# A change to a kernel

A Trainium2 kernel in raw Bass. Each change is traced through the code before it is run; then its result is given, and at the end why.

## The kernel

This version passes the check below. Parts that the changes do not touch are left out, as marked.

~~~python
from contextlib import ExitStack
import concourse.bass as bass
from concourse import mybir
F32 = mybir.dt.float32
F32R = mybir.dt.float32r
U32 = mybir.dt.uint32
I32 = mybir.dt.int32
ALU = mybir.AluOpType
ACT = mybir.ActivationFunctionType
AX_X = mybir.AxisListType.X
P = 128
LN_EPS = 1e-5
RMS_EPS = 1e-6
MASKED = -3.0e38
CHUNK_GROUPS = (6, 6, 6, 6, 6, 2)
BS = 256
SCATTER_GROUPS = 3
TAIL_BLOCKS = 8
GATHER_LAG = 6
RES_AHEAD = 4
FREE = 2
class Plan:
    def __init__(self, NG, NE, GB):
        self.NG = NG
        self.chunks = []
        g = n = 0
        for ng in CHUNK_GROUPS:
            nb = ng * GB * P * 2 // BS + NE - 1
            self.chunks.append((g, ng, n, nb))
            g, n = g + ng, n + nb
        assert g == NG
        self.blocks = n
        self.nb_max = max(c[3] for c in self.chunks)
        self.nt_max = max(c[1] for c in self.chunks) * GB
        self.chunk_of = [c for c, (_, _, _, nb) in enumerate(self.chunks) for _ in range(nb)]
        self.chunk_of_group = [c for c, (_, ng, _, _) in enumerate(self.chunks) for _ in range(ng)]
        self.route, self.scatter, self.avail = {}, {}, []
        free = 0
        for c, (g0, ng, _, _) in enumerate(self.chunks):
            last = g0 + ng - 1
            self.route[last + 1] = c
            it = max(last + 2, free)
            for k in range(0, ng, SCATTER_GROUPS):
                self.scatter[it] = list(range(g0 + k, min(g0 + k + SCATTER_GROUPS, g0 + ng)))
                it += 1
            free = it
            self.avail.append(it)
        self.run, self.it_of = {}, [0] * n
        n, it = 0, 0
        while n < self.blocks:
            ready = sum(c[3] for c, a in zip(self.chunks, self.avail) if a <= it)
            left = ready - n
            later = [a for a in self.avail if a > it]
            if it > NG:
                k = min(left, TAIL_BLOCKS)
            elif later:
                room = [1 if i < NG else FREE for i in range(it, later[0])]
                k = -(-left * room[0] // sum(room))
            else:
                k = left
            self.run[it] = list(range(n, n + k))
            for m in range(n, n + k):
                self.it_of[m] = it
            n, it = n + k, it + 1
        self.front, self.after, self.rest = {}, {}, []
        self.combine, self.res_first, self.res_after = {}, {}, {}
        self.store_after, self.store_end = {}, {}
        last_of = [n0 + nb - 1 for _, _, n0, nb in self.chunks]
        g = 0
        for it in range(NG + 1):
            if g == NG or self.it_of[last_of[self.chunk_of_group[g]]] >= it:
                continue
            u = list(range(GB * g, GB * g + GB))
            self.combine[it] = self.res_first[it] = [g]
            if it < NG:
                self.front[it], u = u[:2], u[2:]
            blocks = self.run[it]
            for k, n in enumerate(blocks[1:]):
                now = -(-len(u) // (len(blocks) - 1 - k))
                self.after[n], u = u[:now], u[now:]
            self.store_end[it] = [g]
            g += 1
        u = GB * g
        for n in [m for m in range(self.blocks) if self.it_of[m] > NG]:
            rate = 2 if n > last_of[-2] else 1
            for _ in range(rate):
                if u < GB * NG and n >= last_of[self.chunk_of_group[u // GB]] + GATHER_LAG:
                    self.after.setdefault(n, []).append(u)
                    u += 1
        self.rest = list(range(u, GB * NG))
        block_of = {u: n for n in self.after for u in self.after[n]}
        end = self.blocks - 1
        loaded_at = 0
        for h in range(g, NG):
            first = block_of.get(GB * h, end)
            self.combine.setdefault(self.it_of[first], []).append(h)
            loaded_at = max(loaded_at, first - RES_AHEAD, *[n for n in self.store_after if h - 4 in self.store_after[n]])
            if GB * h - 13 in self.rest:
                loaded_at = None
            if loaded_at is not None:
                self.res_after.setdefault(loaded_at, []).append(h)
            else:
                loaded_at = end
            if GB * h + GB - 1 in block_of and block_of[GB * h + GB - 1] < end:
                self.store_after.setdefault(block_of[GB * h + GB - 1] + 1, []).append(h)
        self.iterations = it_end = self.it_of[end] + 1
        stored = [h for n in self.store_after for h in self.store_after[n]]
        self.store_last = [h for h in range(g, NG) if h not in stored]
        self.res_last = [h for h in range(g, NG) if h not in [x for n in self.res_after for x in self.res_after[n]]]
    def row_of(self, n):
        _, _, n0, nb = self.chunks[self.chunk_of[n]]
        k = n - n0
        even = (nb + 1 - n0 % 2) // 2
        if n % 2 == 0:
            return n0 + (k // 2 if n0 % 2 == 0 else (k - 1) // 2)
        return n0 + even + (k // 2 if n0 % 2 else (k - 1) // 2)
    def halves(self, c):
        _, _, n0, nb = self.chunks[c]
        return (nb + 1 - n0 % 2) // 2
    def at(self, table, it):
        return table.get(it, [])
    def late_out(self, it):
        before = self.at(self.run, it - 1)
        return before[-1] if before and it <= self.NG else None
    def turned_first(self, it):
        return [m for m in self.at(self.run, it)
                if m < 2 or self.avail[self.chunk_of[m]] > self.it_of[m - 2]]
    def turned_after(self, n):
        m = n + 2
        return m if m < self.blocks and self.avail[self.chunk_of[m]] <= self.it_of[n] else None
    def turned_in(self, m):
        return self.it_of[m] if m in self.turned_first(self.it_of[m]) else self.it_of[m - 2]
    def rows_first(self, it):
        return [m for m in range(self.blocks) if self.avail[self.chunk_of[m]] == it
                and (m < 2 or self.turned_in(m - 2) < it)]
    def rows_after(self, m):
        k = m + 2
        return k if k < self.blocks and self.avail[self.chunk_of[k]] <= self.turned_in(m) else None
    def first_weights(self, it):
        return [m for m in range(self.blocks) if self.avail[self.chunk_of[m]] == it
                and (m < 2 or self.it_of[m - 2] < it)]
    def first_weights_after(self, n):
        k = n + 2
        return k if k < self.blocks and self.avail[self.chunk_of[k]] <= self.it_of[n] else None
    def out_in(self, n):
        it = self.it_of[n]
        if self.at(self.run, it)[-1] == n:
            if it < self.NG:
                return it + 1
            return self.it_of[n + 1] if n + 1 < self.blocks else it
        return it
    def second_weights(self, it):
        return [m for m in range(self.blocks) if self.avail[self.chunk_of[m]] == it
                and (m < 2 or self.out_in(m - 2) < it)]
    def second_weights_after(self, n):
        k = n + 2
        return k if k < self.blocks and self.avail[self.chunk_of[k]] <= self.out_in(n) else None
    def outs_after(self, n):
        it = self.it_of[n]
        o = []
        if n > 0 and self.out_in(n - 1) == it and self.late_out(it) != n - 1:
            o.append(n - 1)
        if n == self.blocks - 1:
            o.append(n)
        return o
def gnn_moe_kernel(nc, x, adj, eps, W1, b1, rms_w, W2, b2, router_w, w1, eb1, w2, eb2, out):
    NB, N, D = x.shape
    H = W1.shape[1]
    NE = router_w.shape[0]
    GB = 4
    T = GB * N
    NG = NB // GB
    KC = D // P
    NJ = H // P
    NA = 3
    BT = BS // P
    assert (N, D, T, KC, BT) == (P, 256, 512, 2, 2)
    plan = Plan(NG, NE, GB)
    NBLK, NTM, NBM = plan.blocks, plan.nt_max, plan.nb_max
    ROWS_MAX = NBM * BS
    EXPERT_MAX = -(-NTM * P // BS)
    xs_dram = [nc.dram_tensor(f"xs{i}", [ROWS_MAX, D], F32, kind="Internal").ap() for i in range(2)]
    ys_dram = [nc.dram_tensor(f"ys{i}", [ROWS_MAX, D], F32, kind="Internal").ap() for i in range(2)]
    x2_dram = nc.dram_tensor("x2d", [NG, P, GB * D], F32, kind="Internal").ap()
    xn2_dram = nc.dram_tensor("xn2d", [NG, P, GB * D], F32, kind="Internal").ap()
    w1_dram = nc.dram_tensor("w1d", [NE, P, 2 * KC * D], F32, kind="Internal").ap()
    w2_dram = nc.dram_tensor("w2d", [NE, P, 2 * KC * D], F32, kind="Internal").ap()
    b2_dram = nc.dram_tensor("b2d", [NE, P, D], F32, kind="Internal").ap()
    with ExitStack() as ctx:
        def sb(name, shape, dt=F32):
            return ctx.enter_context(nc.sbuf_tensor(name, shape, dt))
# ... lines 192 to 196 left out
        before = sb("before", [P, P], F32R)
# ... lines 198 to 206 left out
        ROWS = 2 * NJ + 2 * KC * NE
# ... lines 208 to 283 left out
        def bank(name):
            return ctx.enter_context(nc.psum_tensor(name, [P, 512], F32))
        A = [bank("A0"), bank("A1")]
        O = [bank("O0"), bank("O1")]
        X = [bank("X0"), bank("X1")]
        F = [bank("F0"), bank("F1")]
        S = {}
        def sem(name):
            S[name] = ctx.enter_context(nc.semaphore("s_" + name))
# ... lines 293 to 309 left out
        CONST = 9 + 2 * len(chunk_tiles)
        RA, RA_GAP = 13, 11
        RC, RC_SLOT = 31, 20
        SMALL = 16 * 6
        def J(g, j):
            return g * NJ + j + 1
        def K(g, c):
            return g * KC + c + 1
        def uses(k, ring):
            return k // ring + 1
        def scattered(c):
            last = plan.chunks[c][0] + plan.chunks[c][1]
            return [16 * 2 * GB * len([g for g in range(last) if g % 3 == s]) for s in range(3)]
        def block_rows(dram, n):
            c = plan.chunk_of[n]
            k = plan.row_of(n) - plan.chunks[c][2]
            return dram[c % 2][k * BS:(k + 1) * BS, :].rearrange("(p t) d -> p t d", p=P)
        def burst(it):
            return len(plan.at(plan.run, it)) >= 4
        def out_bank(n):
            it = plan.out_in(n)
            last = plan.at(plan.run, min(it, NG))[-1]
            return (last - n) % 2
        block = ctx.enter_context(nc.Block())
        @block.sync
        def _(sp):
            def load_x(g):
                sp.dma_start(x_in[:, g % 3, :, :], x[g * GB:(g + 1) * GB, :, :].rearrange("b n d -> n b d")).then_inc(S[f"xl{g % 3}"], 16)
            def load_adj(g):
                sp.dma_start(adj_in[:, g % 2, :, :], adj[g * GB:(g + 1) * GB, :, :].rearrange("b n m -> n b m")).then_inc(S[f"adj{g % 2}"], 16)
            def chunk_rows(n):
                for s, v in enumerate(scattered(plan.chunk_of[n])):
                    sp.wait_ge(S[f"sc{s}"], v)
            def load_rows(n):
                if n >= 2:
                    sp.wait_ge(S["bT"], n - 1)
                sp.dma_start(xb[:, n % 2, :, :], block_rows(xs_dram, n)).then_inc(S[f"rows{n % 2}"], 16)
            known = {}
            def know(n):
                if n is None or n in known:
                    return
                c = plan.chunk_of[n]
                if n < plan.chunks[c][2] + 2:
                    sp.wait_ge(S["rc"], RC * (c + 1))
                v = sp.value_load(load_no[0:1, plan.row_of(n):plan.row_of(n) + 1], min_val=0, max_val=2 * NE - 1)
                known[n] = v % NE, v < NE
            def load_first(n):
                know(n)
                e, new = known[n]
                if n >= 2:
                    sp.wait_ge(S["bH"], n - 1)
                sp.dma_start(w1_in[:, n % 2, :, :, :].rearrange("p s k f -> p (s k f)").bitcast(F32).unsqueeze(1),
                             w1_dram[bass.ds(e, 1), :, :].rearrange("e p f -> p e f"), cond=new).then_inc(S[f"w1_{n % 2}"], 16)
            def load_second(n):
                know(n)
                e, new = known[n]
                if n >= 2:
                    sp.wait_ge(S["bY"], n - 1)
                sp.dma_start(w2_in[:, n % 2, :, :, :].rearrange("p s k f -> p (s k f)").bitcast(F32).unsqueeze(1),
                             w2_dram[bass.ds(e, 1), :, :].rearrange("e p f -> p e f"), cond=new).then_inc(S[f"w2_{n % 2}"], 16)
            def load_bias(n):
                know(n)
                e, new = known[n]
                if n >= 2:
                    sp.wait_ge(S["yb"], n - 1)
                sp.dma_start(b2_in[:, n % 2, :].unsqueeze(1),
                             b2_dram[bass.ds(e, 1), :, :].rearrange("e p f -> p e f"), cond=new).then_inc(S[f"b2_{n % 2}"], 16)
            def store_block(n):
                c = plan.chunk_of[n]
                if c >= 2 and n == plan.chunks[c][2]:
                    g_end = plan.chunks[c - 2][0] + plan.chunks[c - 2][1]
                    sp.wait_ge(S["sum"], g_end * GB)
                sp.wait_ge(S["yb"], n + 1)
                sp.dma_start(block_rows(ys_dram, n), yb[:, n % 2, :, :]).then_inc(S[f"ys{n % 2}"], 16)
                m = plan.second_weights_after(n)
                if m is not None:
                    load_bias(m)
            def after_out(n):
                m = plan.second_weights_after(n)
                if m is not None:
                    load_second(m)
            def after_turn(n):
                m = plan.rows_after(n)
                if m is not None:
                    load_rows(m)
            def load_res(g):
                if g >= 4:
                    sp.wait_ge(S[f"out{g % 4}"], 16 * (g // 4))
                sp.wait_ge(S["res_out"], 16 * (g + 1))
                sp.dma_start(res[:, g % 4, :, :], x2_dram[g].rearrange("p (b d) -> p b d", b=GB)).then_inc(S[f"res{g % 4}"], 16)
            def store_group(g):
                sp.wait_ge(S["sum"], GB * (g + 1))
                sp.dma_start(out[g * GB:(g + 1) * GB, :, :].rearrange("b n d -> n b d"), res[:, g % 4, :, :]).then_inc(S[f"out{g % 4}"], 16)
# ... lines 403 to 412 left out
            def load_expert(e):
                sp.dma_start(ew_stage[:, e % 2, 0, :].rearrange("p (k f) -> p k f", k=KC),
                             w1[e].rearrange("(k p) f -> p k f", p=P)).then_inc(S[f"ew{e % 2}"], 16)
                sp.dma_start(ew_stage[:, e % 2, 1, :].rearrange("p (k f) -> p k f", k=KC),
                             w2[e].rearrange("(k p) f -> p k f", p=P)).then_inc(S[f"ew{e % 2}"], 16)
            def store_expert(e):
                sp.wait_ge(S["part"], 2 * e + 1)
                sp.dma_start(w1_dram[e], w1_in[:, e % 2, :, :, :].rearrange("p s k f -> p (s k f)").bitcast(F32)).then_inc(S[f"ew_out{e % 2}"], 16)
                sp.wait_ge(S["part"], 2 * e + 2)
                sp.dma_start(w2_dram[e], w2_in[:, e % 2, :, :, :].rearrange("p s k f -> p (s k f)").bitcast(F32)).then_inc(S[f"ew_out{e % 2}"], 16)
            sp.wait_ge(S["eb2"], 16)
            sp.dma_start(b2_dram.rearrange("e p d -> p e d"), eb2_stage).then_inc(S["eb_out"], 16)
            for it in range(plan.iterations):
# ... lines 426 to 463 left out
                            sp.wait_ge(S[f"ew_out{s}"], 16 * NE)
                        sp.wait_ge(S["eb_out"], 16)
                    load_first(n)
                for n in plan.second_weights(it):
                    load_second(n)
                    load_bias(n)
                for g in plan.at(plan.scatter, it):
                    if g >= 3:
                        sp.wait_ge(S[f"sc{g % 3}"], 128 * (g // 3))
                    if g == 0:
                        for s in range(2):
                            sp.wait_ge(S[f"ew_out{s}"], 16 * NE)
                    sp.wait_ge(S["norm_out"], 16 * (g + 1))
                    sp.dma_start(xst[:, g % 3, :, :], xn2_dram[g].rearrange("p (b d) -> p b d", b=GB)).then_inc(S[f"stg{g % 3}"], 16)
                for n in plan.at(plan.run, it)[:1]:
                    know(plan.first_weights_after(n))
                for n in plan.turned_first(it):
                    after_turn(n)
                for n in plan.at(plan.run, it):
                    m = plan.first_weights_after(n)
                    if m is not None:
                        load_first(m)
                    for o in plan.outs_after(n):
                        after_out(o)
                    m = plan.turned_after(n)
                    if m is not None:
                        after_turn(m)
                    for o in plan.outs_after(n):
                        store_block(o)
                    for g in plan.at(plan.store_after, n):
                        store_group(g)
                    for g in plan.at(plan.res_after, n):
                        load_res(g)
                    if n + 1 in plan.at(plan.run, it):
                        know(plan.first_weights_after(n + 1))
                for g in plan.at(plan.store_end, it):
                    store_group(g)
            for g in plan.store_last:
                store_group(g)
                if g + 4 in plan.res_last:
                    load_res(g + 4)
            for s in range(4):
                sp.wait_ge(S[f"out{s}"], 16 * (NG // 4))
        @block.gpsimd
        def _(pool):
            pool.memset(ident[:, :], 0.0).then_inc(S["const"], 1)
            pool.memset(ones[:, :], 1.0).then_inc(S["const"], 1)
            pool.memset(neg_half[:, :], -0.5).then_inc(S["const"], 1)
            pool.memset(zeros, 0.0).then_inc(S["const"], 1)
            for nt in chunk_tiles:
                pool.memset(first_tile[nt][:, :, :], 1.0).then_inc(S["const"], 1)
            pool.memset(first_expert[:, :], 1.0).then_inc(S["const"], 1)
            pool.iota(rev[:, :], [[-1, NE]], base=NE, channel_multiplier=0, allow_small_or_imprecise_dtypes=True).then_inc(S["const"], 1)
            pool.iota(slots_no[:, :], [[BS, NBM]], base=0, channel_multiplier=0, allow_small_or_imprecise_dtypes=True).then_inc(S["const"], 1)
            pool.wait_ge(S["const"], 7 + len(chunk_tiles))
            pool.affine_select(out=ident[:, :], in_=ident[:, :], compare_op=ALU.not_equal, fill=1.0, base=0,
                               pattern=[[-1, P]], channel_multiplier=1).then_inc(S["const"], 1)
            pool.affine_select(out=diag[:, 1, :], in_=ones[:, :], compare_op=ALU.is_gt, fill=0.0, base=0,
                               pattern=[[1, P]], channel_multiplier=-1).then_inc(S["const"], 1)
            for nt in chunk_tiles:
                pool.memset(first_tile[nt][:, :, 0:1], 0.0).then_inc(S["const"], 1)
            def add_eps(g):
                if g < 2:
                    pool.wait_ge(S["epsI"], 1)
                pool.wait_ge(S[f"adj{g % 2}"], 16 * uses(g, 2))
                pool.tensor_tensor(adj_in[:, g % 2, :, :], adj_in[:, g % 2, :, :],
                                   eps_ident[:, :].unsqueeze(1).broadcast_to([P, GB, N]), ALU.add).then_inc(S["eps"], 1)
            def scatter(g, tiles):
                c = plan.chunk_of_group[g]
                g0 = plan.chunks[c][0]
                if g == g0 and tiles[0] == 0:
                    pool.wait_ge(S["rc"], RC * c + RC_SLOT)
                    if c < 2:
                        pool.wait_ge(S["zero"], 16 * 8)
                    else:
                        pool.wait_ge(S["bT"], plan.chunks[c - 2][2] + plan.chunks[c - 2][3])
                if tiles[0] == 0:
                    pool.wait_ge(S[f"stg{g % 3}"], 16 * uses(g, 3))
                for b in tiles:
                    t = (g - g0) * GB + b
                    for k in range(2):
                        pool.indirect_dma_start(xs_dram[c % 2], bass.IndirectOffsetOnAxis(ap=slot[:, c % 3, t, k:k + 1], axis=0),
                                                xst[:, g % 3, b, :], None).then_inc(S[f"sc{g % 3}"], 16)
            def gather(g):
                c = plan.chunk_of_group[g]
                g0, _, n0, nb = plan.chunks[c]
                if g == g0:
                    for s in range(2):
                        pool.wait_ge(S[f"ys{s}"], 16 * len([n for n in range(n0 + nb) if n % 2 == s]))
                for b in range(GB):
                    u = g * GB + b
                    if u >= 4:
                        pool.wait_ge(S["sum"], u - 3)
                    for k in range(2):
                        pool.indirect_dma_start(yg[:, u % 4, k, :], None, ys_dram[c % 2],
                                                bass.IndirectOffsetOnAxis(ap=slot[:, c % 3, (g - g0) * GB + b, k:k + 1], axis=0)).then_inc(S[f"yg{u % 4}"], 16)
            def body(it):
                q, n = it - 1, it + 1
                if 0 <= q < NG and not burst(q):
                    power_of_sums(q)
                for g, ts in scatter_halves(q)[4 if burst(q) else 2:]:
                    scatter(g, ts)
                if n < NG:
                    if n + 1 < NG:
                        add_eps(n + 1)
                    pool.wait_ge(S["xn"], GB * (n + 1))
                    if n == 0:
                        pool.wait_ge(S["b2_row"], 16)
                    pool.tensor_tensor(x_in[:, n % 3, :, :], x_in[:, n % 3, :, :],
                                       b2_row[:, :].unsqueeze(1).broadcast_to([P, GB, D]), ALU.add).then_inc(S["xb"], 1)
                for g in plan.at(plan.combine, it):
                    gather(g)
                halves = scatter_halves(it)
                for g, ts in halves[:2]:
                    scatter(g, ts)
                if n < NG:
                    pool.wait_ge(S["ms2"], n + 1)
                    pool.tensor_tensor(rrms[:, :], ms[:, 1, :], neg_half[:, :], ALU.pow).then_inc(S["powr"], 1)
                if burst(it):
                    for g, ts in halves[2:4]:
                        scatter(g, ts)
                if n + 1 < NG:
                    power_of_rows(n + 1)
                if 0 <= it < NG and burst(it):
                    power_of_sums(it)
            def scatter_halves(it):
                return [(g, ts) for g in plan.at(plan.scatter, it) for ts in ((0, 1), (2, 3))]
            def power_of_sums(q):
                pool.wait_ge(S["ve2"], q + 1)
                pool.tensor_tensor(rstd[:, 1, :], var_eps[:, 1, :], neg_half[:, :], ALU.pow).then_inc(S["pow2"], 1)
            def power_of_rows(n):
                pool.wait_ge(S["ve1"], n + 1)
                pool.tensor_tensor(rstd[:, 0, :], var_eps[:, 0, :], neg_half[:, :], ALU.pow).then_inc(S["pow1"], 1)
            power_of_rows(0)
            add_eps(0)
            for it in range(-1, plan.iterations):
                body(it)
        @block.scalar
        def _(act):
            act.dma_start(eps_col[:, :], eps.partition_broadcast(P)).then_inc(S["small"], 16)
            act.dma_start(rows[0:NJ], b1.rearrange("(j p) -> j p", p=P)).then_inc(S["small"], 16)
            act.dma_start(rows[NJ:2 * NJ], rms_w.rearrange("(j p) -> j p", p=P)).then_inc(S["small"], 16)
            r0 = 2 * NJ
            act.dma_start(rows[r0:r0 + KC * NE], eb1.rearrange("e (k p) -> (e k) p", p=P)).then_inc(S["small"], 16)
            for kc in range(KC):
                r0 = 2 * NJ + KC * NE + kc * NE
                act.dma_start(rows[r0:r0 + NE], router_w[:, kc * P:(kc + 1) * P]).then_inc(S["small"], 16)
            def turn_high(m):
                act.wait_ge(S["bT"], m + 1)
                act.activation(bT_hi[:, m % 2, :, :].rearrange("p k s -> p (k s)"), F[0][:, :], ACT.Copy).then_inc(S["bT_hi"], 1)
            def split_W(n):
                src, dst = ((W1_stage, W1_hi), (W2_stage, W2_hi))[n]
                act.wait_ge(S[("W1", "W2")[n]], 16)
                act.activation(dst[:, :, :], src, ACT.Copy).then_inc(S["W_hi"], 1)
            def split_expert(e):
                act.wait_ge(S[f"ew{e % 2}"], 32 * (e // 2 + 1))
                if e >= 2:
                    act.wait_ge(S[f"ew_out{e % 2}"], 32 * (e // 2))
                for w, dst in enumerate((w1_in, w2_in)):
                    act.activation(dst[:, e % 2, 0, :, :].rearrange("p k f -> p (k f)"), ew_stage[:, e % 2, w, :], ACT.Copy).then_inc(S["W_hi"], 1)
            def copy_rms(g):
                act.wait_ge(S["rms"], g + 1)
                if g >= 1:
                    act.wait_ge(S["y"], J(g - 1, NJ - 1))
                act.activation(rb[:, :], X[1][:, :], ACT.Copy).then_inc(S["rb"], 1)
            def body(it):
                g, q, n = it, it - 1, it + 1
                gnn, nxt, prv = 0 <= it < NG, n < NG, 0 <= q < NG
                def silu(j):
                    act.wait_ge(S["y"], J(g, j))
                    act.activation(y[:, J(g, j) % NA, :], y[:, J(g, j) % NA, :], ACT.Silu, scale=rms_w_col[:, j:j + 1]).then_inc(S["silu"], 1)
                def high(j):
                    act.wait_ge(S["silu"], J(g, j))
                    if J(g, j) > NA:
                        act.wait_ge(S["prj"], J(g, j) - NA)
                    act.activation(act_hi[:, J(g, j) % NA, :], y[:, J(g, j) % NA, :], ACT.Copy).then_inc(S["act_hi"], 1)
                def copy_agg(c):
                    act.wait_ge(S["agg"], K(n, c))
                    act.activation(agg_hi[:, c, :], X[c][:, :], ACT.Copy).then_inc(S["agg_hi"], 1)
                    act.wait_ge(S["agg_lo"], K(n, c))
                    act.activation(agg[:, c, :], X[c][:, :], ACT.Copy).then_inc(S["agg_sb"], 1)
                def copy_xT(c):
                    act.wait_ge(S["xT"], K(q, c))
                    act.wait_ge(S["P"], K(min(it, NG - 1), KC - 1))
                    if q >= 1:
                        act.wait_ge(S["logit"], q)
                    act.activation(xT[:, c, :], X[1 - c][:, :], ACT.Copy).then_inc(S["xT_sb"], 1)
                if gnn and not burst(g - 1):
                    copy_rms(g)
                if gnn:
                    silu(0)
                    high(0)
                if nxt:
                    act.wait_ge(S["adjT"], n + 1)
                    if n >= 1:
                        act.wait_ge(S["agg"], K(n - 1, KC - 1))
                    act.activation(adjT[:, :, :].rearrange("p b n -> p (b n)"), X[0][:, :], ACT.Copy).then_inc(S["adj_sb"], 1)
                if gnn:
                    silu(1)
                    high(1)
                if prv:
                    copy_xT(0)
                if gnn:
                    silu(2)
                    high(2)
                if gnn:
                    silu(3)
                    high(3)
                if prv:
                    copy_xT(1)
                if gnn:
                    silu(4)
                    high(4)
                    silu(5)
                    high(5)
# ... lines 679 to 691 left out
                for k, m in enumerate(plan.at(plan.run, it)):
# ... lines 693 to 705 left out
                    if t is not None:
                        turn_high(t)
                    if k == 3 and nxt and burst(it):
                        copy_rms(n)
                c = plan.route.get(it)
# ... lines 711 to 724 left out
        def _(dve):
# ... lines 726 to 731 left out
            def turn_low(m):
                dve.wait_ge(S["bT_hi"], m + 1)
                dve.tensor_tensor(bT_lo[:, m % 2, :, :].rearrange("p k s -> p (k s)"), F[0][:, :],
                                  bT_hi[:, m % 2, :, :].rearrange("p k s -> p (k s)").bitcast(F32), ALU.subtract).then_inc(S["bT_lo"], 1)
            def block_out(n, src):
                dve.wait_ge(S["bY"], n + 1)
                dve.wait_ge(S[f"b2_{n % 2}"], 16 * uses(n, 2))
                if n >= 2:
                    dve.wait_ge(S[f"ys{n % 2}"], 16 * (n // 2))
                dve.tensor_tensor(yb[:, n % 2, :, :], src[:, :].rearrange("p (t d) -> p t d", t=BT),
                                  b2_in[:, n % 2, :].unsqueeze(1).broadcast_to([P, BT, D]), ALU.add).then_inc(S["yb"], 1)
            def split_low(e):
                for w, dst in enumerate((w1_in, w2_in)):
                    dve.wait_ge(S["W_hi"], 2 + 2 * e + w + 1)
                    dve.tensor_tensor(dst[:, e % 2, 1, :, :].rearrange("p k f -> p (k f)"), ew_stage[:, e % 2, w, :],
                                      dst[:, e % 2, 0, :, :].rearrange("p k f -> p (k f)").bitcast(F32), ALU.subtract).then_inc(S["part"], 1)
            def combine(u):
                g, b = u // GB, u % GB
                if b == 0:
                    dve.wait_ge(S[f"res{g % 4}"], 16 * uses(g, 4))
                dve.wait_ge(S[f"yg{u % 4}"], 32 * uses(u, 4))
                dve.scalar_tensor_tensor(out=res[:, g % 4, b, :], in0=yg[:, u % 4, 0, :], scalar=weight[:, 0, u:u + 1],
                                         in1=res[:, g % 4, b, :], op0=ALU.mult, op1=ALU.add).then_inc(S["part2"], 1)
                dve.wait_ge(S["part2"], u + 1)
                dve.scalar_tensor_tensor(out=res[:, g % 4, b, :], in0=yg[:, u % 4, 1, :], scalar=weight[:, 1, u:u + 1],
                                         in1=res[:, g % 4, b, :], op0=ALU.mult, op1=ALU.add).then_inc(S["sum"], 1)
            def route(c, part):
# ... lines 759 to 772 left out
                elif part == 1:
# ... lines 774 to 784 left out
                    dve.tensor_tensor(eq[:, 0:nt, :], eq[:, 0:nt, :], rev[:, :].unsqueeze(1).broadcast_to(bc), ALU.mult).then_inc(ra, 1)
                else:
                    dve.wait_ge(ra, r0 + 9)
                    dve.tensor_reduce(pick[:, 1, 0:nt], eq[:, 0:nt, :], AX_X, ALU.max).then_inc(ra, 1)
# ... lines 789 to 794 left out
            def place_slots(c, part):
# ... lines 796 to 846 left out
                elif part == 6:
# ... lines 848 to 854 left out
                    dve.wait_ge(rc, r0 + 23)
                    half = plan.halves(c)
                    for a, b in ((1, half), (half + 1, nb)):
                        dve.tensor_tensor(fresh_f[:, a:b], expert_f[0:1, 1, a:b], expert_f[0:1, 1, a - 1:b - 1], ALU.not_equal).then_inc(rc, 1)
                else:
                    for f in range(KC):
                        dve.wait_ge(rc, r0 + (26 if f == 0 else 29))
                        dve.tensor_tensor(ended[:, 0:nb, :], of_expert[:, 0:nb, :],
                                          eb1_col.rearrange("p (e k) -> p k e", k=KC)[:, f:f + 1, :].broadcast_to([P, nb, NE]), ALU.mult).then_inc(rc, 1)
                        if f == 0:
                            dve.scalar_tensor_tensor(out=load_no[:, n0:n0 + nb], in0=fresh_f[:, 0:nb], scalar=-float(NE), in1=load_f[:, 0:nb],
                                                     op0=ALU.mult, op1=ALU.add).then_inc(rc, 1)
                            dve.wait_ge(rc, r0 + 27)
                        else:
                            dve.wait_ge(rc, r0 + 30)
                        dve.tensor_reduce(b1_of[:, f, n0:n0 + nb], ended[:, 0:nb, :], AX_X, ALU.add).then_inc(rc, 1)
            def row_stats(n):
                dve.wait_ge(S[f"xl{n % 3}"], 16 * uses(n, 3))
                for t in range(GB):
                    dve.bn_stats(stats[:, 0, t, :], x_in[:, n % 3, t, :]).then_inc(S["st1"], 1)
                dve.wait_ge(S["st1"], GB * (n + 1))
                for t in range(GB):
                    dve.bn_aggr(mean_var[:, 0, t, :], stats[:, 0, t, :]).then_inc(S["ag1"], 1)
                dve.wait_ge(S["ag1"], GB * (n + 1))
                dve.tensor_scalar(var_eps[:, 0, :], mean_var[:, 0, :, 1], LN_EPS, None, ALU.add).then_inc(S["ve1"], 1)
            def add_residual(q):
                dve.wait_ge(S["prj"], J(q, NJ - 1))
                dve.wait_ge(S["xb"], q + 1)
                if q >= 1:
                    dve.wait_ge(S["res_out"], 16 * q)
                for h in range(2):
                    dve.tensor_tensor(x2[:, 2 * h:2 * h + 2, :].rearrange("p b d -> p (b d)"), O[h][:, :],
                                      x_in[:, q % 3, 2 * h:2 * h + 2, :].rearrange("p b d -> p (b d)"), ALU.add).then_inc(S["x2"], 1)
            def sum_stats(q):
                for t in range(GB):
                    dve.wait_ge(S["x2"], 2 * q + t // 2 + 1)
                    dve.bn_stats(stats[:, 1, t, :], x2[:, t, :]).then_inc(S["st2n"], 1)
                dve.wait_ge(S["st2n"], GB * (q + 1))
                for t in range(GB):
                    dve.bn_aggr(mean_var[:, 1, t, :], stats[:, 1, t, :]).then_inc(S["ag2"], 1)
                dve.wait_ge(S["ag2"], GB * (q + 1))
                dve.tensor_scalar(var_eps[:, 1, :], mean_var[:, 1, :, 1], LN_EPS, None, ALU.add).then_inc(S["ve2"], 1)
            def square_form(n):
                for c in range(KC):
                    dve.wait_ge(S["V"], K(n, c))
                    dve.wait_ge(S["agg_sb"], K(n, c))
                    dve.scalar_tensor_tensor(out=quad[:, c, :], in0=X[c][:, :], scalar=c2_col[:, c:c + 1], in1=agg[:, c, :],
                                             op0=ALU.add, op1=ALU.mult).then_inc(S["P"], 1)
            def mean_squares(n):
                dve.wait_ge(S["ss"], n + 1)
                dve.tensor_scalar(ms[:, 0, :], X[0][:, 0:GB], 1.0 / H, s0_col[:, 0:1], ALU.mult, ALU.add).then_inc(S["ms1"], 1)
                dve.wait_ge(S["ms1"], n + 1)
                if n >= 1:
                    dve.wait_ge(S["powr"], n)
                dve.tensor_scalar(ms[:, 1, :], ms[:, 0, :], 0.0, RMS_EPS, ALU.max, ALU.add).then_inc(S["ms2"], 1)
            def rms_diagonal(n):
                dve.wait_ge(S["powr"], n + 1)
                if n >= 1:
                    dve.wait_ge(S["rms"], n)
                dve.tensor_tensor(diag[:, :, :], ident[:, :].unsqueeze(1).broadcast_to([P, GB, N]),
                                  rrms[:, :].unsqueeze(2).broadcast_to([P, GB, N]), ALU.mult).then_inc(S["diag"], 1)
            def body(it):
# ... lines 917 to 921 left out
                def scaled(j):
                    dve.wait_ge(S["hid"], J(g, j))
                    if j == 0:
                        dve.wait_ge(S["rb"], g + 1)
                    if J(g, j) > NA:
                        dve.wait_ge(S["act_hi"], J(g, j) - NA)
                        dve.wait_ge(S["act_lo"], J(g, j) - NA)
                    dve.scalar_tensor_tensor(out=y[:, J(g, j) % NA, :], in0=A[j % 2][:, :], scalar=b1_col[:, j:j + 1], in1=rb[:, :],
                                             op0=ALU.add, op1=ALU.mult).then_inc(S["y"], 1)
                def low(j):
                    dve.wait_ge(S["act_hi"], J(g, j))
                    dve.tensor_tensor(act_lo[:, J(g, j) % NA, :], y[:, J(g, j) % NA, :], act_hi[:, J(g, j) % NA, :].bitcast(F32),
                                      ALU.subtract).then_inc(S["act_lo"], 1)
                if gnn and not burst(g - 1):
                    rms_diagonal(g)
                if prv and not burst(q):
                    add_residual(q)
                if gnn:
# ... lines 940 to 942 left out
                if gnn:
                    scaled(1)
                if prv and not burst(q):
                    sum_stats(q)
                if gnn:
# ... lines 948 to 1021 left out
                if nxt:
                    square_form(n)
                    if not burst(it):
                        mean_squares(n)
                for m in plan.turned_first(it)[1:]:
# ... lines 1027 to 1030 left out
                for k, m in enumerate(plan.at(plan.run, it)):
# ... lines 1032 to 1037 left out
                    dve.tensor_tensor(gelu_lo[:, m % 2, :, :], gelu[:, :, :], gelu_hi[:, m % 2, :, :].bitcast(F32),
                                      ALU.subtract).then_inc(S["gelu_lo"], 1)
                    if k == 1 and nxt and burst(it):
                        mean_squares(n)
                    for o in plan.outs_after(m):
# ... lines 1043 to 1045 left out
                    if t is not None:
                        turn_low(t)
                    if k == 0 and gnn and burst(it):
                        add_residual(it)
                    if k == 2 and nxt and burst(it):
                        rms_diagonal(n)
                    if k == 1 and gnn and burst(it):
                        sum_stats(it)
                    for u in plan.at(plan.after, m):
# ... lines 1055 to 1063 left out
            def setup_gram():
                dve.wait_ge(S["setup"], 1)
                dve.tensor_copy(gram, X[0][:, 0:3 * P]).then_inc(S["gram"], 1)
                dve.tensor_scalar(c2_col[:, :], X[1][:, 0:KC], 2.0, None, ALU.mult).then_inc(S["gram"], 1)
                dve.tensor_scalar(s0_col[:, :], X[1][:, KC:KC + 1], 1.0 / H, None, ALU.mult).then_inc(S["gram"], 1)
                dve.wait_ge(S["gram"], 1)
                dve.tensor_scalar(gram[:, P:2 * P], gram[:, P:2 * P], 2.0, None, ALU.mult).then_inc(S["gram"], 1)
                dve.wait_ge(S["gram"], 4)
                dve.tensor_copy(G_hi[:, :, :].rearrange("p b d -> p (b d)"), gram).then_inc(S["gram"], 1)
                dve.wait_ge(S["gram"], 5)
                dve.tensor_tensor(G_lo[:, :, :].rearrange("p b d -> p (b d)"), gram,
                                  G_hi[:, :, :].rearrange("p b d -> p (b d)").bitcast(F32), ALU.subtract).then_inc(S["gram"], 1)
            def split_W(n):
                src, hi, lo = ((W1_stage, W1_hi, W1_lo), (W2_stage, W2_hi, W2_lo))[n]
                dve.wait_ge(S["W_hi"], n + 1)
                dve.tensor_tensor(lo[:, :, :], src, hi[:, :, :].bitcast(F32), ALU.subtract).then_inc(S["W_lo"], 1)
# ... lines 1080 to 1096 left out
        def _(pe):
            def three(dst, hi, lo, m_hi, m_lo, start, stop):
                pe.matmul(dst, hi, m_hi, start=start, stop=False, skip_group_check=True)
                pe.matmul(dst, hi, m_lo, start=False, stop=False, skip_group_check=True)
                return pe.matmul(dst, lo, m_hi, start=False, stop=stop, skip_group_check=True)
            def turn(m):
                pe.wait_ge(S[f"rows{m % 2}"], 16 * uses(m, 2))
                if m >= 1:
                    pe.wait_ge(S["bT_lo"], m)
                for c in range(KC):
                    for t in range(BT):
                        mm = pe.transpose(F[0][:, c * BS + t * P:c * BS + (t + 1) * P], xb[:, m % 2, t, c * P:(c + 1) * P], ident[:, :])
                mm.then_inc(S["bT"], 1)
# ... lines 1110 to 1123 left out
            def block_out(m, dst, first):
                pe.wait_ge(S[f"w2_{m % 2}"], 16 * uses(m, 2))
                pe.wait_ge(S["gelu_lo"], m + 1)
                if not first and m >= 2:
                    pe.wait_ge(S["yb"], m - 1)
                for t in range(BT):
                    ts = slice(t * P, (t + 1) * P)
                    for f in range(KC):
                        mm = three(dst[:, t * D:(t + 1) * D], gelu_hi[:, m % 2, f, ts], gelu_lo[:, m % 2, f, ts],
                                   w2_in[:, m % 2, 0, f, :], w2_in[:, m % 2, 1, f, :], f == 0, f == KC - 1)
                mm.then_inc(S["bY"], 1)
            def body(it):
# ... lines 1136 to 1154 left out
                def project(j):
                    pe.wait_ge(S["act_lo"], J(g, j))
                    if j == 0:
                        if g >= 1:
                            pe.wait_ge(S["x2"], 2 * g)
                        else:
                            pe.wait_ge(S["W_lo"], 2)
                    a = J(g, j) % NA
                    for h in range(2):
                        for t in range(2):
                            ts = slice((2 * h + t) * P, (2 * h + t + 1) * P)
                            mm = three(O[h][:, t * D:(t + 1) * D], act_hi[:, a, ts], act_lo[:, a, ts], W2_hi[:, j, :], W2_lo[:, j, :],
                                       j == 0 and t == 0, j == NJ - 1)
                    mm.then_inc(S["prj"], 1)
                def adjacency():
                    pe.wait_ge(S["eps"], n + 1)
                    if n >= 1:
                        pe.wait_ge(S["ms1"], n)
                    for b in range(GB):
                        mm = pe.transpose(X[0][:, b * P:(b + 1) * P], adj_in[:, n % 2, b, :], ident[:, :])
                    mm.then_inc(S["adjT"], 1)
                def aggregate(c):
                    if c == 0:
                        pe.wait_ge(S["xn"], GB * (n + 1))
                        pe.wait_ge(S["adj_sb"], n + 1)
                        if prv:
                            pe.wait_ge(S["xT_sb"], K(q, 1))
                    else:
                        if prv:
                            pe.wait_ge(S["lg"], q + 1)
# ... lines 1185 to 1190 left out
                def gram_rows(c):
                    if c == 0:
                        pe.wait_ge(S["agg_lo"], K(n, KC - 1))
                        pe.wait_ge(S["agg_sb"], K(n, 0))
                        three(X[0][:, :], G_hi[:, 0, :], G_lo[:, 0, :], agg_hi[:, 0, :], agg_lo[:, 0, :], True, False)
                        mm = three(X[0][:, :], G_hi[:, 1, :], G_lo[:, 1, :], agg_hi[:, 1, :], agg_lo[:, 1, :], False, True)
                    else:
                        pe.wait_ge(S["agg_sb"], K(n, 1))
                        mm = three(X[1][:, :], G_hi[:, 2, :], G_lo[:, 2, :], agg_hi[:, 1, :], agg_lo[:, 1, :], True, True)
                    mm.then_inc(S["V"], 1)
                def sum_squares():
                    pe.wait_ge(S["P"], K(n, KC - 1))
                    for t in range(GB):
                        for c in range(KC):
                            mm = pe.matmul(X[0][:, t:t + 1], quad[:, c, t * P:(t + 1) * P], ones[:, 0:1], start=c == 0, stop=c == KC - 1,
                                           skip_group_check=True)
                    mm.then_inc(S["ss"], 1)
                def tokens(c):
                    if c == 0:
                        pe.wait_ge(S["xn2"], GB * (q + 1))
                        if gnn:
                            pe.wait_ge(S["rb"], g + 1)
                        else:
                            pe.wait_ge(S["P"], K(q, 1))
                    else:
                        if nxt:
                            pe.wait_ge(S["adj_sb"], n + 1)
                        else:
                            pe.wait_ge(S["ms1"], NG)
                    for t in range(GB):
                        mm = pe.transpose(X[1 - c][:, t * P:(t + 1) * P], xn2[:, t, c * P:(c + 1) * P], ident[:, :])
                    mm.then_inc(S["xT"], 1)
                def logits():
                    pe.wait_ge(S["xT_sb"], K(q, 1))
                    for t in range(GB):
                        for c in range(KC):
                            mm = pe.matmul(X[1][:, t * NE:(t + 1) * NE], xT[:, c, t * P:(t + 1) * P], wr[:, c, :], start=c == 0, stop=c == KC - 1,
                                           skip_group_check=True)
                    mm.then_inc(S["logit"], 1)
                def rms_rows(g):
                    pe.wait_ge(S["diag"], g + 1)
                    placed = plan.route.get(g - 1)
                    if placed is not None and not burst(g - 1):
                        pe.wait_ge(S["rc"], RC * placed + 1)
                    pe.matmul(X[1][:, :], ones[:, :], diag[:, :, :].rearrange("p b n -> p (b n)"), start=True, stop=True).then_inc(S["rms"], 1)
                def count(c):
                    nt = plan.chunks[c][1] * GB
                    pe.wait_ge(S["ra"], RA * (c + 1))
                    if nxt:
                        pe.wait_ge(S["P"], K(n, 1))
                        if burst(it):
                            pe.wait_ge(S["rb"], n + 1)
                    if c == 0:
                        pe.wait_ge(S["ones"], 3)
                    pe.matmul(X[1][:, 0:NE * nt], before[:, :], both[:, :, 0:nt], start=True, stop=True, skip_group_check=True)
                    pe.matmul(X[1][:, NE * nt:2 * NE * nt], ones_r[:, :], both[:, :, 0:nt], start=True, stop=True,
                              skip_group_check=True).then_inc(S["rank"], 1)
                if gnn:
                    hidden(0)
                    hidden(1)
                    if not burst(g - 1):
                        rms_rows(g)
                if late_n is not None:
# ... lines 1254 to 1285 left out
                if gnn:
                    project(6)
                if nxt and not burst(it):
                    gram_rows(0)
                    gram_rows(1)
                if gnn:
                    project(7)
                if nxt:
                    if burst(it):
                        gram_rows(0)
                        gram_rows(1)
                    else:
                        sum_squares()
                for m in plan.turned_first(it)[1:]:
                    turn(m)
                for k, m in enumerate(plan.at(plan.run, it)):
# ... lines 1302 to 1305 left out
                    if t is not None:
                        turn(t)
                    if k == 0 and nxt and burst(it):
                        sum_squares()
                    if k == 3 and nxt and burst(it):
                        rms_rows(n)
                c = plan.route.get(it)
# ... lines 1313 to 1341 left out
_INS = ['x', 'adj', 'L0_gnn_epsilon', 'L0_gnn_W1', 'L0_gnn_b1', 'L0_gnn_rms_weight', 'L0_gnn_W2', 'L0_gnn_b2',
        'L0_ffn_router_w', 'L0_ffn_w1', 'L0_ffn_b1', 'L0_ffn_w2', 'L0_ffn_b2']
_OUTS = [((128, 128, 256), 'float32')]
def kernel(**inputs):
# ... lines 1346 to 1351 left out
    for name in _INS:
# ... lines 1353 to 1356 left out
        args.append(nc.dram_tensor(f"in_{name}_dram", a.shape, _mybir.dt.from_np(a.dtype), kind="ExternalInput").ap())
    for i, (shape, dtype) in enumerate(_OUTS):
        dt = _mybir.dt.from_np(_np.dtype(dtype))
        args.append(nc.dram_tensor(f"out_{i}_dram", shape, dt, kind="ExternalOutput").ap())
# ... lines 1361 to 1365 left out
~~~

## The check

Each version is built for the chip and then run in the instruction-level simulator with its race detector on. The run must end, and the outputs must be finite and agree with the reference within bounds. A version can fail by a data race, a semaphore race, a deadlock, NaN or inf, wrong values, a read of memory that it has not written, or a refusal by the build. The simulator fills memory that was never written with NaN and refuses most reads of bytes that still belong to an earlier tile. The race detector takes semaphore waits and drains, with what follows from them, as order. Queue order serves between TensorE's matmuls and transposes, except in the row-tile case below; on another engine it does not order a compute instruction's write after an earlier compute instruction's read, whatever the distance. It also counts as data races, when nothing orders them, two engines on one PSUM bank and 32-partition quadrant, reads included; two matmuls from different row tiles of one tiling mode into one bank and quadrant; and two Pool instructions in which different Q7 cores both read or both write the same 16 partitions, the cores being counted from each operand's start partition. A wait on an engine's compute instruction covers its earlier compute instructions. Most reads of SBUF or PSUM bytes last written under another tensor's name are refused, padding included.

## Change 1, to the kernel above

~~~diff
--- before.py
+++ after.py
@@ -12,7 +12,7 @@
 LN_EPS = 1e-5
 RMS_EPS = 1e-6
 MASKED = -3.0e38
-CHUNK_GROUPS = (6, 6, 6, 6, 6, 2)
+CHUNK_GROUPS = (8, 8, 8, 6, 2)
 BS = 256
 SCATTER_GROUPS = 3
 TAIL_BLOCKS = 8
~~~

### Trace

1. The diff has one hunk. `CHUNK_GROUPS` goes from (6,6,6,6,6,2) to (8,8,8,6,2). It alters most of the `Plan` tables, `nt_max` (24 to 32), `nb_max`, the sizes of the DRAM rings `xs`/`ys`, the part of `slot` in use, the count's columns in bank X[1], and wait values on `sc`, `sum`, `ys`, `bT`, `rc`.

2. Sizes. The groups sum to 32, so `assert g == NG` holds. `nb = 4*ng + NE - 1`. NE is not printed; taking 8 gives nb = 39, 39, 39, 31, 15 and 163 blocks. `count` writes up to column 2*NE*nt = 512 of X[1], exactly one 2 KiB bank, which the Trainium skill's PSUM page allows. Routing buffers grow slightly; the SBUF total cannot be formed from the printed lines.

3. Constants. Pool increments `const` 7+L times, then 2+L times, for L = len(chunk_tiles). That matches the wait `7 + len(chunk_tiles)` and `CONST = 9 + 2*len(chunk_tiles)` for any L.

4. Scatter schedule. Last groups are 7, 15, 23, 29, 31. Scatters fall at it = 9-11, 17-19, 25-27, 31-32, 33; `avail` = 12, 20, 28, 33, 34. Does the xst ring still hold? The wait is `128 * (g // 3)`, counted per group, so chunk boundaries do not enter it.

5. Run schedule. it 12-19 runs 5,5,5,5,5,5,5,4 blocks, and it 20-27 the same. it 28-32 has room 1,1,1,1,2: 7,7,7,6,12. Each has at least 4 blocks, so the hooks at k = 0..3 of a burst all occur. Chunk 3 starts at n = 117, it = 33, with 8 blocks per tail iteration.

6. Combine schedule. `last_of[0]` = 38 has it_of 19, so g = 0..7 combine at it 20..27. `last_of[1]` = 77 has it_of 27, so g = 8..12 combine at it 28..32. At the end of it 32 the loop has g = 13: `sum` stands at 52. In the tail, rate is 1 for n ≤ 147, and u = 52 goes to `after[117]`, 53 to `after[118]`, and so on up to u = 63 at `after[128]`.

7. Does the slot ring break? Chunk 4 reuses slot[:, 1], still needed for groups 13..15 of chunk 1, tiles 20..31. Chunk 4 has 8 tiles, so a write of tiles 0..7 would touch only groups 8 and 9, gathered at it 28 and 29. The write itself is in the partly omitted `place_slots`; left open.

8. Does the ys ring break? Chunk 3 reuses ys_dram[1] of chunk 1. `store_block(117)` meets `if c >= 2 and n == plan.chunks[c][2]`, with g_end = 8 + 8 = 16, and waits `sum` ≥ 64. For chunk 2 the same wait is sum ≥ 32 at n = 78, it 28, already reached by it 27; that one is fine.

9. Following the chunk 3 wait. Block 116 is the last of it 32, so `out_in(116)` = 33 and `outs_after(117)` = [116]. `outs_after(118)` = [117]: SP sits at `sp.wait_ge(S["sum"], 64)` before the DMA that increments `ys1`. The 64th increment of `sum` comes from combine(63), which DVE does under `plan.at(plan.after, m)` at m = 128.

10. Can DVE reach m = 128? `block_out(119)` waits `ys1` ≥ 16 * (119 // 2) = 944, that is 59 odd stores, 1 through 117. The 59th is the one SP holds. DVE meets this wait in the outs of m = 120. Before it only `after[117]` to `after[119]`, at most `after[120]`, have run: `sum` is at most 56. SP needs 64, so the two wait on each other. SP is in order and issues no later load either.

11. Does this rest on NE? No: chunk 3's first block falls at it 33 and u = 52 falls on it for any NE that fits; 12 more combines at one per block are needed, while yb has two slots. In the old plan chunk 4 began with groups 12..17 combined at it 27..32, so sum = 72 was already there, which meets its wait of 18*4.

12. Remaining places: scatter for chunk 3 waits `bT` ≥ 78, and chunk 4 waits 117, both passed by it 32. The zeroing of xs rows and the setup are left out.

13. Weighing: a refusal for space or a hidden shape is possible but unsupported. The cycle between `store_block(117)` and `block_out(119)` is met on every schedule. The forecast is a deadlock at the start of chunk 3's stores.

Verdict before the run: it deadlocks (chance of passing: 3 in 100).

### Result

The version deadlocked.

~~~text
DeadlockException: Deadlock detected!
simulate(): machine quiescent with 5 timeline(s) still parked — deadlock:
  Core 0: SP waits for DVE, DVE waits for SP.
  Core 0: SP is stuck at I-5732 (EventSemaphore, just before kernel.py:383): s_sum (Sem207) is 55 and must be >= 64. DVE I-19194 (TensorScalarPtr, kernel.py:756) would add 1, but comes 6 instructions after I-19184, where DVE is stuck; 72 more instructions would add to it.
  Core 0: DVE is stuck at I-19184 (EventSemaphore, just before kernel.py:741): s_b2_1 (Sem130) is 944 and must be >= 960. SP I-5745 (DMACopy, kernel.py:375) would add 16, but comes 3 instructions after I-5732, where SP is stuck; 21 more instructions would add to it.
  Core 0: PL is stuck at I-9180 (RegisterMove, just before kernel.py:558): s_sum (Sem207) is 55 and must be >= 56. DVE I-19194 (TensorScalarPtr, kernel.py:756) would add 1, but comes 6 instructions after I-19184, where DVE is stuck; 72 more instructions would add to it.
  Core 0: PE is stuck at I-31508 (EventSemaphore, just before kernel.py:1099): s_w1_1 (Sem126) is 960 and must be >= 976. SP I-5770 (DMACopy, kernel.py:361) would add 16, but comes 8 instructions after I-5732, where SP is stuck; 20 more instructions would add to it.
  Core 0: ACT is stuck at I-13087 (EventSemaphore, just before kernel.py:699): s_bH (Sem159) is 121 and must be >= 122. PE I-31520 (Matmult, kernel.py:1101) would add 1, but comes 12 instructions after I-31508, where PE is stuck; 41 more instructions would add to it.
~~~

## Trying a fix

Steps 8 to 10 found this fault. SP at `s_sum` 55 of 64 is `store_block(117)`; DVE at `s_b2_1` 944 of 960 is `block_out(119)`, whose `load_bias(119)` follows that store. Step 10's `ys1` wait would be next. A third `ys` buffer cures it. Same slip: `load_res(31)` precedes `store_group(27)`.

~~~diff
--- before.py
+++ after.py
@@ -96,5 +96,5 @@
             self.combine.setdefault(self.it_of[first], []).append(h)
             loaded_at = max(loaded_at, first - RES_AHEAD, *[n for n in self.store_after if h - 4 in self.store_after[n]])
-            if GB * h - 13 in self.rest:
+            if GB * h - 13 in self.rest or block_of.get(GB * h - 13) == end:
                 loaded_at = None
             if loaded_at is not None:
@@ -181,5 +181,5 @@
     EXPERT_MAX = -(-NTM * P // BS)
     xs_dram = [nc.dram_tensor(f"xs{i}", [ROWS_MAX, D], F32, kind="Internal").ap() for i in range(2)]
-    ys_dram = [nc.dram_tensor(f"ys{i}", [ROWS_MAX, D], F32, kind="Internal").ap() for i in range(2)]
+    ys_dram = [nc.dram_tensor(f"ys{i}", [ROWS_MAX, D], F32, kind="Internal").ap() for i in range(3)]
     x2_dram = nc.dram_tensor("x2d", [NG, P, GB * D], F32, kind="Internal").ap()
     xn2_dram = nc.dram_tensor("xn2d", [NG, P, GB * D], F32, kind="Internal").ap()
@@ -324,5 +324,5 @@
             c = plan.chunk_of[n]
             k = plan.row_of(n) - plan.chunks[c][2]
-            return dram[c % 2][k * BS:(k + 1) * BS, :].rearrange("(p t) d -> p t d", p=P)
+            return dram[c % len(dram)][k * BS:(k + 1) * BS, :].rearrange("(p t) d -> p t d", p=P)
         def burst(it):
             return len(plan.at(plan.run, it)) >= 4
@@ -377,6 +377,6 @@
             def store_block(n):
                 c = plan.chunk_of[n]
-                if c >= 2 and n == plan.chunks[c][2]:
-                    g_end = plan.chunks[c - 2][0] + plan.chunks[c - 2][1]
+                if c >= 3 and n == plan.chunks[c][2]:
+                    g_end = plan.chunks[c - 3][0] + plan.chunks[c - 3][1]
                     sp.wait_ge(S["sum"], g_end * GB)
                 sp.wait_ge(S["yb"], n + 1)
@@ -556,5 +556,5 @@
                         pool.wait_ge(S["sum"], u - 3)
                     for k in range(2):
-                        pool.indirect_dma_start(yg[:, u % 4, k, :], None, ys_dram[c % 2],
+                        pool.indirect_dma_start(yg[:, u % 4, k, :], None, ys_dram[c % len(ys_dram)],
                                                 bass.IndirectOffsetOnAxis(ap=slot[:, c % 3, (g - g0) * GB + b, k:k + 1], axis=0)).then_inc(S[f"yg{u % 4}"], 16)
             def body(it):
~~~

With three buffers `store_block(117)` needs `sum` 32, long reached, and `store_block(148)` needs 64, reached at block 128. With 163 blocks, u = 111 is combined at the last block, 162, so group 27 is stored in `store_last`; the second edit moves `load_res(31)` from n = 161 to just behind that store. Left-out lines that use `ys_dram` or `res_last` are the main risk, with the tail never yet run. SBUF is unchanged. A pass is likely. Chance of passing: 85 in 100.

The patched version passed the check.

The run confirms that a third `ys` buffer cures the deadlock and adds no order; the patched version was not run on a chip. It keeps (8, 8, 8, 6, 2) and costs one more internal DRAM tensor. "the second edit moves `load_res(31)`" is false: it is the first hunk of the printed diff. "with the tail never yet run" is too: the deadlocked run had reached blocks 117 to 120. No run tested that hunk alone; its need rests on the printed `Plan` and `load_res`, not on a run.

## Why change 1 failed

The deciding rule is the code's own semaphore arithmetic over in-order streams: a chunk's first store may wait only for combines that need nothing SP issues behind that wait. Under (6, 6, 6, 6, 6, 2) chunk 5 was protected as well as chunk 4: unit 95 follows block 152, before the wait for 96 at block 155. A chip would hang too (not run): the Trainium skill's page on debugging hangs lists unsatisfiable semaphore waits as a cause.

The trace in hindsight. Steps 8 to 10 decided it: the wait for 64 in `store_block(117)` against units spread to block 128. Step 10 is false in naming DVE's stop: "DVE meets this wait in the outs of m = 120". The wait on `b2_1` comes before the `ys1` wait in `block_out`, and DVE was parked there. `outs_after(120)` precedes `after[120]`, so `sum` is 55, within that step's bound of 56. The result confirms the assumed NE of 8, since 960 on the odd semaphore is block 119. Step 7 stayed open on left-out `place_slots`, and step 2 on the unformed SBUF total; the build did not refuse it, and the patched version passed with both as they were. The trace did not follow the tail to its end, where `load_res(31)` would have waited at block 161 for the store of group 27 in `store_last`.

To carry over. When chunk sizes feeding a ring of buffers change, compute for each chunk's first store how many combines the schedule has placed before it. If some come later, check whether the engine running them needs anything that the waiting queue issues afterwards.
